# A change to a kernel

A Trainium2 kernel in raw Bass. Each change is traced through the code before it is run; then its result is given, and at the end why.

## The inputs

From the reference program:

~~~python
kernel_name = 'mk_xattn_ffn_d4_seqx_r4_4601e8'
~~~

The reference program's inputs, by name, type and shape:

~~~text
x: float32 [8, 512, 256]
ctx_1024: float32 [8, 512, 256]
mask_BxS2_if0: int32 [8, 512]
mask_Bx1x1xS2_bf1: bool [8, 1, 1, 512]
L0_xattn_Wk: float32 [256, 256]
L0_xattn_bk: float32 [256]
L0_xattn_Wv: float32 [256, 256]
L0_xattn_bv: float32 [256]
L0_xattn_Wq: float32 [256, 256]
L0_xattn_bq: float32 [256]
L0_xattn_Woff: float32 [80, 256]
L0_xattn_boff: float32 [80]
L0_xattn_Wo: float32 [256, 256]
L0_xattn_bo: float32 [256]
L0_ffn_router_w: float32 [256, 14]
L0_ffn_w1: float32 [14, 256, 512]
L0_ffn_b1: float32 [14, 512]
L0_ffn_w2: float32 [14, 512, 256]
L0_ffn_b2: float32 [14, 256]
L1_xattn_Wq: float32 [256, 256]
L1_xattn_bq: float32 [256]
L1_xattn_Wk: float32 [256, 256]
L1_xattn_bk: float32 [256]
L1_xattn_Wv: float32 [256, 256]
L1_xattn_bv: float32 [256]
L1_xattn_Wo: float32 [256, 256]
L1_xattn_bo: float32 [256]
L1_ffn_w1: float32 [1024, 256]
L1_ffn_b1: float32 [1024]
L1_ffn_w2: float32 [256, 1024]
L1_ffn_b2: float32 [256]
L2_xattn_W_Q: float32 [256, 1024]
L2_xattn_W_K: float32 [256, 1024]
L2_xattn_W_V: float32 [256, 1024]
L2_xattn_W_O: float32 [1024, 256]
L2_ffn_W_r: float32 [256, 256]
L2_ffn_W_k: float32 [256, 256]
L2_ffn_W_v: float32 [256, 256]
L2_ffn_mu_r: float32 [256]
L2_ffn_mu_k: float32 [256]
L3_xattn_Wq: float32 [256, 256]
L3_xattn_bq: float32 [256]
L3_xattn_Wk: float32 [256, 256]
L3_xattn_bk: float32 [256]
L3_xattn_Wv: float32 [256, 256]
L3_xattn_bv: float32 [256]
L3_xattn_Wo: float32 [256, 256]
L3_xattn_bo: float32 [256]
L3_ffn_g1: float32 [256]
L3_ffn_w_qkv: float32 [256, 768]
L3_ffn_w_o: float32 [256, 256]
L3_ffn_g2: float32 [256]
L3_ffn_w_router: float32 [256, 8]
L3_ffn_w1: float32 [8, 256, 512]
L3_ffn_w2: float32 [8, 512, 256]
~~~

## The kernel

This version passes the check below. Parts that the changes do not touch are left out, as marked.

~~~python
from contextlib import ExitStack
import concourse.bass as bass
from concourse import mybir
F32 = mybir.dt.float32
BF16 = mybir.dt.bfloat16
I32 = mybir.dt.int32
U32 = mybir.dt.uint32
ACT = mybir.ActivationFunctionType
ALU = mybir.AluOpType
AX_X = mybir.AxisListType.X
P = 128
B, S, D = 8, 512, 256
QT = S // P
TILES = B * QT
DK = D // P
# ... lines 16 to 32 left out
        self.nT = sb("normed_T", [P, DK, B * S])
# ... lines 34 to 49 left out
def batch_cols(b):
    return bass.ds(b * S, S)
# ... lines 52 to 73 left out
def norm_stage(nc, C, keep=None, gain=None, layer=True, src=None):
    src = C.x if src is None else src
    uid = C.n
    with ExitStack() as ctx:
# ... lines 78 to 85 left out
        turned = [ctx.enter_context(nc.psum_tensor(f"turned{i}_{uid}", [P, S], F32)) for i in range(2 * DK)]
# ... lines 87 to 89 left out
        with nc.Block() as block:
# ... lines 91 to 156 left out
            def _(act):
                for n in range(norms):
                    rms = gain is not None and n == norms - 1
                    act.wait_ge(var_ready, n + 1)
                    nc.scalar.activation(std[:], sq[:], ACT.Sqrt, bias=C.eps[:, int(rms):int(rms) + 1]).then_inc(std_ready, 1)
# ... lines 162 to 176 left out
def wide_attention_stage(nc, C, w):
    uid = C.n
    HD, HG = 64, 2
    G = H // HG
    U = HG * QT
    with ExitStack() as ctx:
# ... lines 183 to 187 left out
        w_g = {m: sb(f"w_{m}_group", [P, DK, P]) for m in "qk"}
# ... lines 189 to 197 left out
        ps_p, ps_s, ps_t = psum("ps_proj", 2), psum("ps_scores", 2), psum("ps_turned", 2)
# ... lines 199 to 206 left out
        def steps(eng, project, first, second, group, output, vector=False):
            project(0, 0, 0)
            for s in range(2):
                first(0, 0, 0, s)
            def units(b, g, u, following):
                for s in range(U):
                    if s == U - 2 and following is not None and not vector:
                        project(*following, 1 - u)
                    if vector:
                        second(b, g, u, s)
                    if s < U - 2:
                        first(b, g, u, s + 2)
                    elif following is not None:
                        first(*following, 1 - u, s + 2 - U)
                    if not vector:
                        second(b, g, u, s)
                if vector and following is not None:
                    project(*following, 1 - u)
                group(b, g, u)
            def batch(b, last):
                with eng.Fori(0, G // 2 - 1) as pair:
                    for u in range(2):
                        units(b, pair * 2 + u, u, (b, pair * 2 + (u + 1)))
                units(b, G - 2, 0, (b, G - 1))
                units(b, G - 1, 1, None if last else (b + 1, 0))
                output(b)
            with eng.Fori(0, B - 1) as b:
                batch(b, False)
            batch(B - 1, True)
        none = lambda *a: None
        with nc.Block() as block:
# ... lines 238 to 243 left out
            def _(pool):
                pool.wait_ge(weights, 64)
                with pool.Fori(0, B) as b:
                    pool.wait_ge(v_projected, b * G)
                    nc.gpsimd.tensor_copy(kv_chunk[:], C.ctxT[:, :, batch_cols(b)]).then_inc(kv_staged, 1)
# ... lines 249 to 253 left out
            def _(pe):
                pe.wait_ge(weights, 64)
                def project(b, g, u):
                    n = b * G + g
                    pe.wait_ge(w_staged, (n + 1) * 2)
                    pe.wait_ge(qk_ready, n)
                    if not isinstance(b, int) or b:
                        pe.wait_ge(out_taken, (b - 1 if isinstance(g, int) and g == 0 else b) * QT)
                    pe.wait_ge(kv_staged, b + 1)
                    for i in range(DK):
                        nc.tensor.matmul(ps_p[0][:], w_g["q"][:, i, :], C.nT[:, i, batch_cols(b)], start=(i == 0),
                                         stop=(i == DK - 1))
                    for i in range(DK):
                        ins = nc.tensor.matmul(ps_p[1][:], w_g["k"][:, i, :], kv_chunk[:, i, :], start=(i == 0),
                                               stop=(i == DK - 1))
                    ins.then_inc(projected, 1)
                    pe.wait_ge(v_ready, n)
                    for t in range(QT):
                        for i in range(DK):
                            ins = nc.tensor.matmul(ps_v[:, t * P:(t + 1) * P], kv_chunk[:, i, t * P:(t + 1) * P],
                                                   w_all["v"][:, i, bass.ds(g * P, P)], start=(i == 0), stop=(i == DK - 1))
                    ins.then_inc(v_projected, 1)
# ... lines 276 to 302 left out
                def output(b):
                    pe.wait_ge(heads_copied, (b + 1) * G)
                    pe.wait_ge(qk_ready, (b + 1) * G + (0 if isinstance(b, int) else 1))
                    for t in range(QT):
                        pe.wait_ge(out_taken, b * QT + max(t - 1, 0))
                        for c in range(G):
                            ins = nc.tensor.matmul(ps_p[t % 2][:, :D], headsT[:, c, t * P:(t + 1) * P], wo[:, c, :],
                                                   start=(c == 0), stop=(c == G - 1))
                        ins.then_inc(out_ready, 1)
                steps(pe, project, first, second, group, output)
            @block.scalar
            def _(act):
                def project(b, g, u):
                    act.wait_ge(projected, b * G + g + 1)
                    nc.scalar.activation(q[u][:], ps_p[0][:], ACT.Copy, scale=float(HD) ** -0.5)
                    nc.scalar.activation(k[u][:], ps_p[1][:], ACT.Copy)
                    act.drain().then_inc(qk_ready, 1)
# ... lines 320 to 324 left out
                def second(b, g, u, s):
# ... lines 326 to 329 left out
                    nc.scalar.activation(probsT[h][:, :, t * P:(t + 1) * P],
                                         ps_t[s % 2][:].rearrange("p (c q) -> p c q", c=QT), ACT.Copy).then_inc(copied, 1)
                def group(b, g, u):
                    n = b * G + g
                    act.wait_ge(summed, n + 1)
                    nc.scalar.activation(headsT[:, bass.ds(g, 1), :].rearrange("p g t -> p (g t)") if not isinstance(g, int)
                                         else headsT[:, g, :], ps_o[:], ACT.Copy).then_inc(heads_copied, 1)
                steps(act, project, first, second, group, none)
            @block.vector
            def _(dve):
                def project(b, g, u):
                    dve.wait_ge(v_projected, b * G + g + 1)
                    nc.vector.tensor_copy(v[u][:], ps_v[:].rearrange("p (t c) -> p t c", t=QT)).then_inc(v_ready, 1)
# ... lines 343 to 355 left out
                def output(b):
                    for t in range(QT):
                        dve.wait_ge(out_ready, b * QT + t + 1)
                        x_tile = C.x[:, b * QT + t, :]
                        nc.vector.tensor_tensor(x_tile, x_tile, ps_p[t % 2][:, :D], ALU.add).then_inc(out_taken, 1)
# ... lines 361 to 368 left out
def channel_mix_stage(nc, C, w):
    with ExitStack() as ctx:
        sb, psum = stage_tensors(nc, ctx, C.n)
        wr, wk, wv = (sb(n, [P, DK, D]) for n in ("w_r", "w_k", "w_v"))
        mu, rest = sb("mu", [P, 2, DK]), sb("one_less_mu", [P, 2, DK])
# ... lines 374 to 380 left out
        with nc.Block() as block:
            @block.sync
            def _(sp):
                for to, of in ((wr, w["r"]), (wk, w["k"]), (wv, w["v"])):
                    sp.dma_start(to[:], of.rearrange("(c p) n -> p c n", p=P)).then_inc(weights, 16)
                sp.dma_start(mu[:], w["mu"]).then_inc(weights, 16)
            @block.vector
            def _(dve):
# ... lines 389 to 392 left out
                with dve.Fori(0, B // 2) as pair:
                    for u in range(2):
# ... lines 395 to 406 left out
                        for c in range(DK):
                            dve.wait_ge(k_ready, b * DK + c + 1)
                            bank = ps_k[u * DK + c]
# ... lines 410 to 456 left out
def router_stage(nc, C, w, experts, share, capacity=None, add=None):
    E, N = experts, TILES * experts
    BITS = 30
    with ExitStack() as ctx:
# ... lines 461 to 474 left out
            before, zeros = sb("before", [P, E, TILES]), sb("zeros", [P, TILES])
# ... lines 476 to 478 left out
        turned, taken, less_max, exp_ready = C.sem("turned"), C.sem("taken"), C.sem("less_max"), C.sem("exp_ready")
# ... lines 480 to 487 left out
        with nc.Block() as block:
            @block.sync
            def _(sp):
                for to, of in loads:
                    sp.dma_start(to[:], of).then_inc(weights, 16)
# ... lines 493 to 496 left out
            def _(act):
                act.wait_ge(zeroed, 1)
                with act.Fori(0, B // 2) as pair:
                    for u in range(2):
                        b = pair * 2 + u
                        act.wait_ge(logitsT_ready, b + 1)
                        nc.scalar.activation(logitsT[:E, u, :], ps_l[u][:E, :], ACT.Copy).then_inc(logitsT_copied, 1)
# ... lines 504 to 506 left out
            def _(pe):
                pe.wait_ge(weights, 16 * len(loads))
                with pe.Fori(0, B // 2) as pair:
                    for u in range(2):
# ... lines 511 to 517 left out
                        pe.wait_ge(taken, pair * 2)
# ... lines 519 to 531 left out
            def _(dve):
                dve.wait_ge(weights, 16 * len(loads))
                with dve.Fori(0, B // 2) as pair:
                    for u in range(2):
                        b = pair * 2 + u
                        dve.wait_ge(turned, b + 1)
                        nc.vector.tensor_copy(logits[:, bass.ds(b * QT, QT), :],
                                              ps_t[u][:].rearrange("p (t e) -> p t e", t=QT)[:, :, :E]).then_inc(taken, 1)
# ... lines 540 to 621 left out
def quantised_stage(nc, C, w):
    F = 1024
    FK = F // P
    with ExitStack() as ctx:
# ... lines 626 to 662 left out
        def bias(dve, b, scale, inv, tmp):
# ... lines 664 to 671 left out
        with nc.Block() as block:
# ... lines 673 to 685 left out
            def _(dve):
# ... lines 687 to 703 left out
                nc.vector.tensor_reduce(top[:], C.nT[:].rearrange("p c t -> p (c t)"), AX_X, ALU.max).then_inc(top_ready, 1)
# ... lines 705 to 763 left out
            def _(act):
                act.wait_ge(w_turned, 1)
                nc.scalar.activation(w1T[:, 0, :], ps_w[0][:], ACT.Copy).then_inc(w_copied, 1)
                act.wait_ge(w_turned, 2)
                nc.scalar.activation(w1T[:, 1, :], ps_w[0][:], ACT.Copy).then_inc(w_copied, 1)
                for i in range(2):
                    act.wait_ge(w_turned, 3 + i)
                    nc.scalar.activation(w2T[:, 4 * i:4 * i + 4, :].rearrange("p c d -> p (c d)"), ps_w[0][:],
                                         ACT.Copy).then_inc(w_copied, 1)
                act.wait_ge(n_scaled, 1)
                for c in range(DK):
                    with act.Fori(0, B // 2) as pair:
                        for u in range(2):
                            b = pair * 2 + u
                            act.wait_ge(n_ready, pair * 2 + c * B)
                            nc.scalar.activation(relu_n[:, u, :], C.nT[:, c, batch_cols(b)], ACT.Relu,
                                                 scale=r_in[:, 0:1]).then_inc(relu_ready, 1)
                act.wait_ge(scales_ready, 1)
                with act.Fori(0, B) as b:
                    for f in range(FK):
# ... lines 784 to 788 left out
                        nc.scalar.activation(relu_h[:, f % 2, :], ps_h[f % 4][:], ACT.Relu, scale=q_scale[:, f:f + 1],
                                             bias=q_bias[:, f:f + 1]).then_inc(relu2_ready, 1)
            @block.tensor
            def _(pe):
# ... lines 793 to 808 left out
                def hidden(b, f, ready):
# ... lines 810 to 812 left out
                    ins.then_inc(ready, 1)
# ... lines 814 to 844 left out
def deformable_stage(nc, C, w):
    HD, ROWS = D // H, S + 1
    N = H * NK
    HALF = H // 2
    NH = HALF * NK
    PAIR = 4 * HD
    with ExitStack() as ctx:
# ... lines 852 to 855 left out
        bkv, bq, bo = sb("b_kv", [P, 2 * D]), sb("b_q", [P, D]), sb("b_o", [P, D])
# ... lines 857 to 900 left out
        with nc.Block() as block:
            @block.sync
            def _(sp):
                for to, of in loads:
                    sp.dma_start(to[:], of).then_inc(loaded, 16)
# ... lines 906 to 910 left out
                with sp.Fori(0, B // 2) as pair:
                    for u in range(2):
                        b = pair * 2 + u
                        sp.wait_ge(kv_taken, (b + 1) * QT)
                        for t in range(QT):
                            for ahead in range(2):
                                sp.dma_start(table_of(u, ahead)[t * P:(t + 1) * P],
# ... lines 918 to 943 left out
            def _(act):
                act.wait_ge(loaded, 16 * len(loads))
                def prepare(b):
                    act.wait_ge(q_ready, b * QT)
                    act.wait_ge(kv_ready, b * QT)
                    nc.scalar.activation(kv_chunk[:], C.ctxT[:, :, batch_cols(b)], ACT.Copy)
                    nc.scalar.activation(n_chunk[:], C.nT[:, :, batch_cols(b)], ACT.Copy)
                    act.drain().then_inc(staged, 1)
                    for c in range(DK):
                        act.wait_ge(qT_ready, b * DK + c + 1)
                        nc.scalar.activation(qT[:, c, :], ps_qT[c][:], ACT.Identity, bias=bq_col[:, c:c + 1]) \
                            .then_inc(qT_taken, 1)
                def batch(b, more):
                    for half in range(2 * QT):
                        act.wait_ge(shifted, b * (2 * QT) + half + 1)
                        nc.scalar.activation(score[:], score[:], ACT.Exp).then_inc(exp_ready, 1)
                        if more and half == QT - 1:
# ... lines 961 to 966 left out
            def _(pe):
# ... lines 968 to 971 left out
                def headsT_before(b):
                    return 0 if isinstance(b, int) and b == 0 else (b - 1) * DK
# ... lines 974 to 1004 left out
                def output(b):
                    for c in range(DK):
                        pe.wait_ge(sampled, b + 1)
                        for t in range(QT):
                            ins = nc.tensor.transpose(ps_qT[c][:, t * P:(t + 1) * P], heads[:, t, c * P:(c + 1) * P],
                                                      C.ident[:])
                        ins.then_inc(headsT_turned, 1)
                    for t in range(QT):
                        pe.wait_ge(headsT_copied, (b + 1) * DK)
                        pe.wait_ge(out_taken, b * QT + t)
                        for c in range(DK):
                            ins = nc.tensor.matmul(ps_o[0][:, :D], headsT[:, c, t * P:(t + 1) * P], wo[:, c, :],
                                                   start=(c == 0), stop=(c == DK - 1))
                        ins.then_inc(out_ready, 1)
                prepare(0)
                with pe.Fori(0, B - 1) as b:
                    prepare(b + 1)
                    output(b)
                output(B - 1)
            @block.vector
            def _(dve):
# ... lines 1026 to 1037 left out
                def prepare(b, u, n):
                    now = bass.ds(b, 1)
                    dve.wait_ge(table_written[u], n * (32 * QT))
                    for t in range(QT):
# ... lines 1042 to 1044 left out
                        nc.vector.tensor_tensor(q[u][:, t, :], ps_q[t % 2][:, :D], bq[:], ALU.add).then_inc(q_taken, 1)
# ... lines 1046 to 1056 left out
                    nc.vector.tensor_scalar(whole[:], pos[:], inv_length[:, now], ROUND, ALU.mult, ALU.add)
                    dve.drain()
                    nc.vector.tensor_scalar(whole[:], whole[:], -ROUND, neg_length[:, now], ALU.add, ALU.mult)
# ... lines 1060 to 1062 left out
                    nc.vector.tensor_scalar(over[:], pos[:], 0.0, length[:, now], ALU.is_lt, ALU.mult)
# ... lines 1064 to 1072 left out
                    nc.vector.tensor_tensor(whole[:], whole[:], over[:], ALU.subtract)
                    dve.drain()
                    nc.vector.tensor_tensor(pos[:], pos[:], whole[:], ALU.subtract)
# ... lines 1076 to 1081 left out
                def batch(b, u, n, more):
                    for t in range(QT):
                        tile = b * QT + t
                        for half in range(2):
# ... lines 1086 to 1088 left out
                            by = lambda m: m[u][:, t, own].unsqueeze(2).broadcast_to([P, NH, 2 * HD])
                            nc.vector.tensor_tensor(lo[:], pairs[:, :, :2 * HD], by(w_lo), ALU.mult)
                            nc.vector.tensor_tensor(hi[:], pairs[:, :, 2 * HD:], by(w_hi), ALU.mult)
# ... lines 1092 to 1105 left out
                            nc.vector.tensor_tensor(score[:], score[:], per_head, ALU.subtract)
# ... lines 1107 to 1121 left out
                        if t + 2 < QT or more:
                            nc.vector.tensor_copy(index_tile[t % 2][:], index[:, (t + 2) % QT, :]).then_inc(index_ready, 1)
                        if t == 1 and more:
# ... lines 1125 to 1146 left out
def stacked_attention_stage(nc, C, w, cross=True, causal=False, rope=False, biased=False, masked=False, res=None):
    res = C.x if res is None else res
    uid = C.n
    HD = D // H
    HH, HQ = H // DK, H // DK // 2
    U = HQ * QT
    BLOCKS = {"q": ((0, 0, 3, True), (3, 1, 2, True), (5, 2, 1, True)),
              "k": ((0, 0, 3, False), (3, 0, 2, False), (5, 0, 1, False))}
    MAX_PARTS = 2
    MAX_ROW = 6 * HD + int(masked)
    ROWS = MAX_ROW + MAX_PARTS
# ... lines 1158 to 1164 stand in the diff
        names = ["q", "k", "v"] + (["q_swap", "k_swap"] if rope else [])
        W = {m: sb(f"w_{m}", [P, DK, D]) for m in names}
        wo = sb("w_o", [P, DK, D])
        kv_chunk = sb("kv_chunk", [P, DK, S])
        full = {m: sb(f"{m}_full", [P, S]) for m in "qk"}
        rest = sb("rest", [P, S])
        parts = {m: sb(f"{m}_parts", [P, 3, S], BF16) for m in "qk"}
        stack = {m: [sb(f"{m}_stack{c}", [P, HH, S], BF16) for c in range(DK)] for m in "qk"}
        v = [sb(f"v{c}", [P, QT, HH, VW]) for c in range(DK)]
        parts_dram = {m: [nc.dram_tensor(f"{m}_parts_dram{c}_{uid}", [3, HD, HH, S], BF16, kind="Internal").ap()
                          for c in range(DK)] for m in "qk"}
# ... lines 1176 to 1182 left out
        if rope:
            cos, sin = sb("cos", [P, S]), sb("sin", [P, S])
            turn = sb("turn", [P, S])
        if biased:
            bq, bk = sb("b_q", [P, DK]), sb("b_k", [P, DK])
# ... lines 1188 to 1194 left out
        ps_p, ps_s, ps_t = psum("ps_proj", 2), psum("ps_scores", 2), psum("ps_scores_T", 2)
# ... lines 1196 to 1198 left out
        q_projected, k_projected, v_projected = C.sem("q_projected"), C.sem("k_projected"), C.sem("v_projected")
        taken0, taken1, v_ready = C.sem("bank0_taken"), C.sem("bank1_taken"), C.sem("v_ready")
        full_ready, q_split, k_split = C.sem("full_ready"), C.sem("q_split"), C.sem("k_split")
        written = [C.sem(f"parts_written{c}") for c in range(DK)]
# ... lines 1203 to 1205 left out
        scored_T, exp_done, roped = C.sem("scored_T"), C.sem("exp_done"), C.sem("roped")
# ... lines 1207 to 1211 left out
        if rope:
            loads += [(cos, w["cos"]), (sin, w["sin"])]
        if biased:
            loads += [(bq, w["bq"]), (bk, w["bk"]),
# ... lines 1216 to 1221 left out
            return (t + 1) * P if causal else S
        def first_query(t):
            return t * P if causal else 0
        def turns(b, g):
# ... lines 1226 to 1249 stand in the diff
        with nc.Block() as block:
            @block.sync
            def _(sp):
                for to, of in loads:
                    sp.dma_start(to[:], of).then_inc(weights, 16)
# ... lines 1255 to 1273 stand in the diff
                    sp.wait_ge(written[c], writes)
                    for m in "qk":
                        for row, part, n, over in BLOCKS[m]:
                            rows = stack[m][c][row * HD:(row + n) * HD, own, :]
                            of = parts_dram[m][c][part:part + n if not over else part + 1, :, own, :] \
                                .rearrange("i d h t -> i d (h t)")
                            if over:
                                of = of.broadcast_to([n, HD, HQ * S])
                            sp.dma_start(rows, of).then_inc(stacked[g], 16)
# ... lines 1283 to 1289 stand in the diff
                    if ahead is not None:
                        quads = sp.snap(ahead[0] * 4 + ahead[1] + 1)
                    if now is None:
                        stack_quad(0, ahead[1], 96)
                        stack_quad(0, ahead[1] + 2, 96)
                    elif not (isinstance(now[0], int) and now[0] == B - 1):
                        sp.wait_ge(scored_T, done)
                        stack_quad(now[0] + 1, now[1], writes)
                    if ahead is not None:
                        c, x = ahead[1] // 2, ahead[1] % 2
                        sp.wait_ge(max_split, quads)
                        for i in range(MAX_PARTS):
                            sp.dma_start(stack["q"][c][MAX_ROW + i:MAX_ROW + i + 1, x * HQ:(x + 1) * HQ, :],
                                         max_parts[x][:, i, :]).then_inc(max_stacked[x], 16)
                none = lambda *a: None
                steps(sp, project, none, quad, none)
# ... lines 1306 to 1326 stand in the diff
                pe.wait_ge(prepared, 1)
                pe.wait_ge(cleared, 10)
                pe.sem_inc(summed, 1)
                def matmuls(bank, m, c, rhs, done):
                    for i in range(DK):
                        ins = nc.tensor.matmul(bank[:], W[m][:, i, c * P:(c + 1) * P], rhs(i), start=(i == 0),
# ... lines 1333 to 1356 stand in the diff
                            ins = nc.tensor.matmul(ps_p[0][:, t * P:(t + 1) * P], kv_chunk[:, i, t * P:(t + 1) * P],
                                                   W["v"][:, i, c * P:(c + 1) * P], start=(i == 0), stop=(i == DK - 1))
                    ins.then_inc(v_projected, 1)
# ... lines 1360 to 1395 left out
                def turn_outputs(b, g):
                    m = b * 4 + g
                    pe.wait_ge(copied, m + 1)
                    pe.wait_ge(max_split, turns(b, g))
                    pe.wait_ge(normalised, m)
# ... lines 1401 to 1407 stand in the diff
                        if ahead is not None:
# ... lines 1409 to 1414 stand in the diff
                        m = ahead[0] * 4 + ahead[1]
                        pe.wait_ge(maxed, (m + 1) * U + 1)
                        if now is not None:
                            pe.wait_ge(normalised, now[0] * 4 + now[1])
                        pe.wait_ge(max_split, m)
                        nc.tensor.transpose(ps_m[:, :P], neg_max[ahead[1] % 2][:], C.ident[:]).then_inc(max_turned, 1)
                    if now is not None:
                        sums(*now, QT - 1)
                def output(b, at0, at1):
                    taken = (taken0, taken1)
                    turn_outputs(b, 3)
                    for c in range(DK):
                        pe.wait_ge(taken[c], (at0, at1)[c])
                        pe.wait_ge(normalised, (b + 1) * 4)
                        for t in range(QT):
                            ins = nc.tensor.transpose(ps_p[c][:, t * P:(t + 1) * P], heads[:, t, c * P:(c + 1) * P],
                                                      C.ident[:])
                        ins.then_inc(turned, 1)
                    for t in range(QT):
                        pe.wait_ge(headsT_ready, b + 1)
                        pe.wait_ge(taken[t % 2], (at0, at1)[t % 2] + 1 + t // 2)
                        for c in range(DK):
                            ins = nc.tensor.matmul(ps_p[t % 2][:, :D], headsT[:, c, t * P:(t + 1) * P], wo[:, c, :],
                                                   start=(c == 0), stop=(c == DK - 1))
                        ins.then_inc(out_ready, 1)
                none = lambda *a: None
                steps(pe, project, values, quad, output)
            @block.scalar
# ... lines 1443 to 1470 stand in the diff
                    m = b * 4 + g
                    for u in range(U):
                        i, h = u // HQ, u % HQ
                        act.wait_ge(scored_T, m * U + u + 1)
                        if h == 0:
                            act.wait_ge(summed, m * QT + i)
                        q0 = first_query(i)
# ... lines 1478 to 1483 stand in the diff
                        act.wait_ge(turned, b * DK + c + 1)
                        nc.scalar.activation(headsT[:, c, :], ps_p[c][:], ACT.Copy).then_inc((taken0, taken1)[c], 1)
                    act.drain().then_inc(headsT_ready, 1)
                none = lambda *a: None
                steps(act, project, none, quad, output)
            @block.vector
            def _(dve):
                dve.wait_ge(weights, 16 * len(loads))
                if masked:
                    nc.vector.tensor_scalar(mask[:], mask_in[:], 1.0, -NEG, ALU.subtract, ALU.mult)
                if biased:
                    nc.vector.tensor_scalar(bq[:], bq[:], scale, None, ALU.mult)
# ... lines 1496 to 1499 left out
                for c in range(DK):
                    for m in "qk":
                        nc.vector.memset(stack[m][c][6 * HD:6 * HD + 4], 1.0).then_inc(cleared, 1)
                    nc.vector.memset(v[c][:, :, :, HD + 1:], 0.0).then_inc(cleared, 1)
                    nc.vector.memset(v[c][:, :, :, HD:HD + 1], 1.0).then_inc(cleared, 1)
# ... lines 1505 to 1523 stand in the diff
                    if biased:
                        by = bv[:, c * P:(c + 1) * P].rearrange("p (h d) -> p h d", h=HH).unsqueeze(1) \
                            .broadcast_to([P, QT, HH, HD])
                        nc.vector.tensor_tensor(v[c][:, :, :, :HD], of, by, ALU.add).then_inc(v_ready, 1)
                    else:
                        nc.vector.tensor_copy(v[c][:, :, :, :HD], of).then_inc(v_ready, 1)
                    dve.drain().then_inc(taken0, 1)
                def normalise(b, g):
                    dve.wait_ge(outs_turned, b * 4 + g + 1)
                    of = ps_m[:].rearrange("p (t h w) -> p t h w", h=HQ, t=QT)
                    nc.vector.reciprocal(recip[:], of[:, :, :, HD])
                    dve.drain()
# ... lines 1536 to 1545 stand in the diff
                            for t in range(QT):
# ... lines 1547 to 1552 stand in the diff
                        dve.wait_ge(max_stacked[x], (b * DK + g // 2) * (16 * MAX_PARTS))
                        nc.vector.tensor_copy(max_parts[x][:, 0, :], ps_m[:U, :P])
                        dve.drain()
                        nc.vector.tensor_tensor(max_parts[x][:, 1, :], ps_m[:U, :P], max_parts[x][:, 0, :], ALU.subtract)
                        dve.drain().then_inc(max_split, 1)
                def output(b, at0, at1):
                    normalise(b, 3)
                    for t in range(QT):
                        dve.wait_ge(out_ready, b * QT + t + 1)
                        x_tile = res[:, b * QT + t, :]
                        taken = (taken0, taken1)[t % 2]
                        if biased:
                            nc.vector.tensor_tensor(added[:], ps_p[t % 2][:, :D], bo[:], ALU.add).then_inc(taken, 1)
                            dve.drain()
                            nc.vector.tensor_tensor(x_tile, x_tile, added[:], ALU.add)
                            dve.drain()
                        else:
                            nc.vector.tensor_tensor(x_tile, x_tile, ps_p[t % 2][:, :D], ALU.add).then_inc(taken, 1)
                steps(dve, project, values, quad, output)
    C.end_stage()
def sparse_experts_stage(nc, C, weights, experts, share, func, R, SLOTS, picks, lower, b2=None):
# ... lines 1574 to 1578 left out
    WIDTH = W1 + W2 + (FK if b2 is not None else 0)
    with ExitStack() as ctx:
# ... lines 1581 to 1599 left out
        b2_e = [sb(f"b2_{u}", [P, D]) for u in range(2)] if b2 is not None else None
# ... lines 1601 to 1616 left out
        PER_W = 16 * (2 if b2 is not None else 1)
# ... lines 1618 to 1620 left out
        with nc.Block() as block:
# ... lines 1622 to 1643 left out
            def _(pool):
# ... lines 1645 to 1665 left out
                def fetch(s, u):
# ... lines 1667 to 1671 left out
                    if b2 is not None:
# ... lines 1673 to 1695 left out
            def _(pe):
                pe.wait_ge(loaded, 16)
                pe.wait_ge(marked, 1)
                of = marks[:].rearrange("p e t -> p (e t)")
                nc.tensor.matmul(ps_h[0][:, :N], below[:], of, start=True, stop=True)
                nc.tensor.matmul(ps_h[1][:, :N], C.ones[:], of, start=True, stop=True).then_inc(counted, 1)
# ... lines 1702 to 1713 left out
                def turn(s, u, n):
# ... lines 1715 to 1720 left out
                def slot(s, u, n, more):
# ... lines 1722 to 1729 left out
                    if more:
                        turn(s + 1, 1 - u, n + u)
# ... lines 1732 to 1738 left out
                turn(0, 0, 0)
# ... lines 1740 to 1745 left out
            def _(act):
                with act.Fori(0, B // 2) as pair:
                    for u in range(2):
                        b = pair * 2 + u
                        act.wait_ge(scattered[u], pair * (16 * QT * picks))
                        for t in range(QT):
                            act.wait_ge(turned, b * QT + t + 1)
                            nc.scalar.activation(rows[u][:, t, :], ps_x[t % 2][:, :D], ACT.Copy).then_inc(copied, 1)
                def copy_in(s, u):
                    act.wait_ge(in_turned, s + 1)
                    for c in range(DK):
                        nc.scalar.activation(slot_T[u][:, c, :], ps_x[c][:, :R_ROWS], ACT.Copy).then_inc(in_copied, 1)
                def slot(s, u, n, more):
                    act.wait_ge(w_got[u], (n + 1) * PER_W)
                    act.wait_ge(out_ready, n * (2 * R))
                    for f in range(FK):
                        act.wait_ge(hid_ready, s * FK + f + 1)
                        nc.scalar.activation(hidden[u][:, f, :], ps_h[f][:, :R_ROWS], func,
                                             bias=w_e[u][:, W1 + W2 + f:W1 + W2 + f + 1] if b2 is not None else 0.0) \
                            .then_inc(hid_acted, 1)
                    if more:
# ... lines 1767 to 1774 left out
            def _(dve):
# ... lines 1776 to 1840 left out
                with dve.Fori(0, B // 2) as pair:
                    for u in range(2):
                        b = pair * 2 + u
                        dve.wait_ge(turned, pair * (2 * QT))
                        nc.vector.tensor_copy(chunk[u][:], C.nT[:, :, batch_cols(b)]).then_inc(chunk_ready, 1)
# ... lines 1846 to 1873 left out
def build(nc, d, stages=None):
    with ExitStack() as ctx:
        C = Core(nc, ctx, d)
# ... lines 1877 to 1904 left out
        steps = {
# ... lines 1906 to 1978 left out
~~~

## The check

Each version is built for the chip and then run in the instruction-level simulator with its race detector on. The run must end, and the outputs must be finite and agree with the reference within bounds. A version can fail by a data race, a semaphore race, a deadlock, NaN or inf, wrong values, a read of memory that it has not written, or a refusal by the build. The simulator fills memory that was never written with NaN and refuses most reads of bytes that still belong to an earlier tile.

## Change 1, to the kernel above

~~~diff
--- before.py
+++ after.py
@@ -1158,7 +1158,7 @@
     VW = SLOT
     scale = float(HD) ** -0.5
     kvT = C.ctxT if cross else C.nT
-    USES0, USES1 = (3, 2) if rope else (2, 1)
+    USES = 2 if rope else 1
     STACKS = 6 + int(masked)
     with ExitStack() as ctx:
         sb, psum = stage_tensors(nc, ctx, uid)
@@ -1226,24 +1226,27 @@
             return min(b * 4 + g + 3, B * 4) if isinstance(b, int) else b * 4 + g + 3
         def steps(eng, project, values, quad, output):
             for c in range(DK):
-                project(0, c, USES0 * c, USES1 * c)
-                values(0, c, USES0 * c)
-            quad(None, (0, 0))
-            quad(None, (0, 1))
+                for m in "qk":
+                    project(0, c, USES * c, USES * c, m)
+            values(0, 0, DK * USES)
+            quad(None, (0, 0), {})
+            quad(None, (0, 1), {})
             def batch(b, last):
-                more = 0 if last else 1
-                per0, per1 = DK * USES0 + 3, DK * USES1 + 3
-                at0, at1 = DK * USES0 + b * per0, DK * USES1 + b * per1
-                for c in range(DK):
-                    if more:
-                        project(b + 1, c, at0 + c * USES0, at1 + c * USES1)
-                    for x in range(2):
-                        g = 2 * c + x
-                        ahead = (b, g + 2) if g < 2 else ((b + 1, g - 2) if more else None)
-                        quad((b, g), ahead)
-                    if more:
-                        values(b + 1, c, at0 + c * USES0)
-                output(b, at0 + more * DK * USES0, at1 + more * DK * USES1)
+                at0, at1 = DK * USES + 1 + b * (DK * USES + 5), DK * USES + b * (DK * USES + 3)
+                if last:
+                    beside = ({}, {3: lambda: values(b, 1, at0)}, {}, {})
+                    at_output = at0 + 1, at1
+                else:
+                    def projection(c, before0, before1):
+                        return {u: (lambda m=m: project(b + 1, c, before0, before1, m)) for u, m in ((3, "q"), (7, "k"))}
+                    beside = (projection(0, at0, at1),
+                              {3: lambda: values(b, 1, at0 + USES)},
+                              projection(1, at0 + USES + 1, at1 + USES),
+                              {3: lambda: values(b + 1, 0, at0 + (2 * USES + 1))})
+                    at_output = at0 + (2 * USES + 2), at1 + 2 * USES
+                for g in range(4):
+                    quad((b, g), (b, g + 2) if g < 2 else (None if last else (b + 1, g - 2)), beside[g])
+                output(b, *at_output)
             with eng.Fori(0, B - 1) as b:
                 batch(b, False)
             batch(B - 1, True)
@@ -1255,19 +1258,15 @@
                 sp.wait_ge(cleared, 10)
                 if masked:
                     sp.wait_ge(prepared, 1)
-                def project(b, c, at0, at1):
+                def project(b, c, at0, at1, m):
                     before = sp.to_reg(b * (16 * STACKS))
                     halves = sp.to_reg(b * DK + c + 1)
-                    sp.wait_ge(q_split, halves)
-                    if not (isinstance(b, int) and b == 0):
+                    sp.wait_ge(q_split if m == "q" else k_split, halves)
+                    if m == "q" and not (isinstance(b, int) and b == 0):
                         sp.wait_ge(stacked[2 * c], before)
                         sp.wait_ge(stacked[2 * c + 1], before)
-                    for m in "qk":
-                        if m == "k":
-                            sp.wait_ge(k_split, halves)
-                        for i in range(3):
-                            sp.dma_start(parts_dram[m][c][i].rearrange("d h t -> h d t"), parts[m][:, i, :]) \
-                                .then_inc(written[c], 16)
+                    for i in range(3):
+                        sp.dma_start(parts_dram[m][c][i].rearrange("d h t -> h d t"), parts[m][:, i, :]).then_inc(written[c], 16)
                 def stack_quad(b, g, writes):
                     c, x = g // 2, g % 2
                     own = slice(x * HQ, (x + 1) * HQ)
@@ -1283,7 +1282,9 @@
                     if masked:
                         sp.dma_start(stack["k"][c][6 * HD:6 * HD + 1, own, :],
                                      mask[:, batch_cols(b)].unsqueeze(1).broadcast_to([1, HQ, S])).then_inc(stacked[g], 16)
-                def quad(now, ahead):
+                def quad(now, ahead, beside):
+                    for work in beside.values():
+                        work()
                     if now is not None:
                         done = sp.snap((now[0] * 4 + now[1] + 1) * U)
                         writes = sp.snap((now[0] + 2) * 96)
@@ -1306,21 +1307,23 @@
             @block.gpsimd
             def _(pool):
                 pool.wait_ge(weights, 16 * len(loads))
-                def project(b, c, at0, at1):
-                    if c == 0:
+                def project(b, c, at0, at1, m):
+                    if c == 1 and m == "q":
                         pool.wait_ge(v_projected, b * DK)
                         nc.gpsimd.tensor_copy(kv_chunk[:], kvT[:, :, batch_cols(b)]).then_inc(kv_staged, 1)
                     n = b * DK + c
-                    for m, split in (("q", q_split), ("k", k_split)):
-                        pool.wait_ge(full_ready, 2 * n + (1 if m == "q" else 2))
-                        nc.gpsimd.tensor_tensor(rest[:], full[m][:], parts[m][:, 0, :], ALU.subtract)
-                        pool.drain()
-                        nc.gpsimd.tensor_copy(parts[m][:, 1, :], rest[:])
-                        pool.drain()
-                        nc.gpsimd.tensor_tensor(parts[m][:, 2, :], rest[:], parts[m][:, 1, :], ALU.subtract)
-                        pool.drain().then_inc(split, 1)
+                    pool.wait_ge(full_ready, 2 * n + (1 if m == "q" else 2))
+                    nc.gpsimd.tensor_tensor(rest[:], full[m][:], parts[m][:, 0, :], ALU.subtract)
+                    pool.drain()
+                    nc.gpsimd.tensor_copy(parts[m][:, 1, :], rest[:])
+                    pool.drain()
+                    nc.gpsimd.tensor_tensor(parts[m][:, 2, :], rest[:], parts[m][:, 1, :], ALU.subtract)
+                    pool.drain().then_inc(q_split if m == "q" else k_split, 1)
+                def quad(now, ahead, beside):
+                    for work in beside.values():
+                        work()
                 none = lambda *a: None
-                steps(pool, project, none, none, none)
+                steps(pool, project, none, quad, none)
             @block.tensor
             def _(pe):
                 pe.wait_ge(weights, 16 * len(loads))
@@ -1333,24 +1336,21 @@
                                                stop=(i == DK - 1))
                     if done is not None:
                         ins.then_inc(done, 1)
-                def project(b, c, at0, at1):
-                    of_n = lambda i: C.nT[:, i, batch_cols(b)]
-                    of_kv = lambda i: kvT[:, i, batch_cols(b)]
+                def project(b, c, at0, at1, m):
+                    cols = C.nT if m == "q" else kvT
+                    of = lambda i: cols[:, i, batch_cols(b)]
+                    ready = q_projected if m == "q" else k_projected
+                    use = int(m == "k")
+                    if rope:
+                        pe.wait_ge(taken0, at0 + use)
+                        pe.wait_ge(taken1, at1 + use)
+                        matmuls(ps_p[0], m, c, of, None)
+                        matmuls(ps_p[1], m + "_swap", c, of, ready)
+                    else:
+                        pe.wait_ge(*((taken1, at1) if use else (taken0, at0)))
+                        matmuls(ps_p[use], m, c, of, ready)
+                def values(b, c, at0):
                     pe.wait_ge(taken0, at0)
-                    if rope:
-                        pe.wait_ge(taken1, at1)
-                        matmuls(ps_p[0], "q", c, of_n, None)
-                        matmuls(ps_p[1], "q_swap", c, of_n, q_projected)
-                        pe.wait_ge(taken0, at0 + 1)
-                        pe.wait_ge(taken1, at1 + 1)
-                        matmuls(ps_p[0], "k", c, of_kv, None)
-                        matmuls(ps_p[1], "k_swap", c, of_kv, k_projected)
-                    else:
-                        matmuls(ps_p[0], "q", c, of_n, q_projected)
-                        pe.wait_ge(taken1, at1)
-                        matmuls(ps_p[1], "k", c, of_kv, k_projected)
-                def values(b, c, at0):
-                    pe.wait_ge(taken0, at0 + USES0 - 1)
                     pe.wait_ge(kv_staged, b + 1)
                     for t in range(QT):
                         for i in range(DK):
@@ -1401,7 +1401,7 @@
                     for t in range(QT):
                         ins = nc.tensor.transpose(ps_m[:, t * P:(t + 1) * P], outs[:, t * P:(t + 1) * P], C.ident[:])
                     ins.then_inc(outs_turned, 1)
-                def quad(now, ahead):
+                def quad(now, ahead, beside):
                     for u in range(U):
                         if now is not None:
                             scores_T(*now, u)
@@ -1409,6 +1409,8 @@
                             scores(*ahead, u)
                         if now is not None and u == HQ - 1 and now[1]:
                             turn_outputs(now[0], now[1] - 1)
+                        if u in beside:
+                            beside[u]()
                         if now is not None and u % HQ == 1 and u > HQ:
                             sums(*now, u // HQ - 1)
                     if ahead is not None:
@@ -1443,28 +1445,27 @@
             def _(act):
                 act.wait_ge(prepared, 1)
                 act.sem_inc(exp_done, 1)
-                def project(b, c, at0, at1):
+                def project(b, c, at0, at1, m):
                     n = b * DK + c
-                    for i, (m, ready, by, bank, taken) in enumerate((("q", q_projected, scale, 0, taken0),
-                                                                     ("k", k_projected, 1.0, 1, taken1))):
-                        split = q_split if m == "q" else k_split
-                        act.wait_ge(split, n)
-                        if c or not (isinstance(b, int) and b == 0):
-                            act.wait_ge(written[1 - c], (b + c) * 96)
-                        if rope:
-                            act.wait_ge(roped, 2 * n + i + 1)
-                            nc.scalar.activation(parts[m][:, 0, :], full[m][:], ACT.Copy).then_inc(full_ready, 1)
-                        else:
-                            act.wait_ge(ready, n + 1)
-                            args = dict(scale=by, bias=(bq if m == "q" else bk)[:, c:c + 1] if biased else 0.0)
-                            nc.scalar.activation(full[m][:], ps_p[bank][:], ACT.Identity, **args)
-                            nc.scalar.activation(parts[m][:, 0, :], ps_p[bank][:], ACT.Identity, **args).then_inc(taken, 1)
-                            act.drain().then_inc(full_ready, 1)
+                    i = int(m == "k")
+                    act.wait_ge(k_split if i else q_split, n)
+                    if c or not (isinstance(b, int) and b == 0):
+                        act.wait_ge(written[1 - c], (b + c) * 96)
+                    if rope:
+                        act.wait_ge(roped, 2 * n + i + 1)
+                        nc.scalar.activation(parts[m][:, 0, :], full[m][:], ACT.Copy).then_inc(full_ready, 1)
+                    else:
+                        act.wait_ge(k_projected if i else q_projected, n + 1)
+                        args = dict(scale=1.0 if i else scale, bias=(bk if i else bq)[:, c:c + 1] if biased else 0.0)
+                        nc.scalar.activation(full[m][:], ps_p[i][:], ACT.Identity, **args)
+                        nc.scalar.activation(parts[m][:, 0, :], ps_p[i][:], ACT.Identity, **args) \
+                            .then_inc(taken1 if i else taken0, 1)
+                        act.drain().then_inc(full_ready, 1)
                 def copy_outputs(b, g):
                     act.wait_ge(summed, (b * 4 + g + 1) * QT + 1)
                     act.wait_ge(outs_turned, b * 4 + g)
                     nc.scalar.activation(outs[:], ps_o[:], ACT.Copy).then_inc(copied, 1)
-                def quad(now, ahead):
+                def quad(now, ahead, beside):
                     if now is None:
                         return
                     b, g = now
@@ -1478,6 +1479,8 @@
                         nc.scalar.activation(exps[i % 2][:, h, q0:], ps_t[u % 2][:, q0:], ACT.Exp).then_inc(exp_done, 1)
                         if u == HQ - 1 and g:
                             copy_outputs(b, g - 1)
+                        if u in beside:
+                            beside[u]()
                 def output(b, at0, at1):
                     copy_outputs(b, 3)
                     for c in range(DK):
@@ -1505,19 +1508,19 @@
                     nc.vector.memset(neg_max[c][:], 0.0).then_inc(cleared, 1)
                 dve.drain()
                 dve.sem_inc(maxed, 1)
-                def project(b, c, at0, at1):
+                def project(b, c, at0, at1, m):
                     if rope:
                         n = b * DK + c
-                        for i, (m, ready, by) in enumerate((("q", q_projected, scale), ("k", k_projected, 1.0))):
-                            dve.wait_ge(ready, n + 1)
-                            dve.wait_ge(q_split if m == "q" else k_split, n)
-                            nc.vector.scalar_tensor_tensor(out=full[m][:], in0=ps_p[0][:], scalar=by, in1=cos[:],
-                                                           op0=ALU.mult, op1=ALU.mult).then_inc(taken0, 1)
-                            nc.vector.scalar_tensor_tensor(out=turn[:], in0=ps_p[1][:], scalar=by, in1=sin[:],
-                                                           op0=ALU.mult, op1=ALU.mult).then_inc(taken1, 1)
-                            dve.drain()
-                            nc.vector.tensor_tensor(full[m][:], full[m][:], turn[:], ALU.add).then_inc(roped, 1)
-                            dve.drain()
+                        dve.wait_ge(q_projected if m == "q" else k_projected, n + 1)
+                        dve.wait_ge(q_split if m == "q" else k_split, n)
+                        by = scale if m == "q" else 1.0
+                        nc.vector.scalar_tensor_tensor(out=full[m][:], in0=ps_p[0][:], scalar=by, in1=cos[:],
+                                                       op0=ALU.mult, op1=ALU.mult).then_inc(taken0, 1)
+                        nc.vector.scalar_tensor_tensor(out=turn[:], in0=ps_p[1][:], scalar=by, in1=sin[:],
+                                                       op0=ALU.mult, op1=ALU.mult).then_inc(taken1, 1)
+                        dve.drain()
+                        nc.vector.tensor_tensor(full[m][:], full[m][:], turn[:], ALU.add).then_inc(roped, 1)
+                        dve.drain()
                 def values(b, c, at0):
                     dve.wait_ge(v_projected, b * DK + c + 1)
                     of = ps_p[0][:].rearrange("p (t h d) -> p t h d", t=QT, h=HH)
@@ -1536,10 +1539,13 @@
                     to = heads[:, :, g * HQ * HD:(g + 1) * HQ * HD].rearrange("p t (h d) -> p t h d", h=HQ)
                     nc.vector.tensor_tensor(to, of[:, :, :, :HD], recip[:].unsqueeze(3).broadcast_to([P, QT, HQ, HD]),
                                             ALU.mult).then_inc(normalised, 1)
-                def quad(now, ahead):
+                def quad(now, ahead, beside):
                     if now is not None and now[1] and ahead is None:
                         normalise(now[0], now[1] - 1)
-                    if ahead is not None:
+                    if ahead is None:
+                        for work in beside.values():
+                            work()
+                    else:
                         b, g = ahead
                         m, x = b * 4 + g, g % 2
                         for h in range(HQ):
@@ -1547,6 +1553,8 @@
                                 dve.wait_ge(scored, m * U + h * QT + t + 1)
                                 nc.vector.tensor_reduce(neg_max[x][:, h * QT + t:h * QT + t + 1],
                                                         ps_s[t % 2][:, :keys(t)], AX_X, ALU.max, negate=True).then_inc(maxed, 1)
+                                if h * QT + t in beside:
+                                    beside[h * QT + t]()
                             if h == 1 and now is not None and now[1]:
                                 normalise(now[0], now[1] - 1)
                         dve.wait_ge(max_turned, m + 1)
~~~

### Trace

1. Hunks, in order.
- `USES0, USES1` become one `USES` (2 with rope, else 1).
- `steps`: projections split per `m`; `values(0,1)` leaves the prologue; work is hung on quads through `beside`; new `at0`, `at1` bases for `taken0`, `taken1` (banks `ps_p[0]`, `ps_p[1]`).
- SP `project` per `m` (`q_split`, `k_split`, `stacked`, `parts_dram`, `written`); its quad runs `beside` first.
- Pool: `kv_chunk` is staged in project c=1, m="q"; a quad is added.
- PE: `project` per `m`, `values` waits plain `at0`, `beside` at u.
- ACT: `project` per `m`, `beside` after the exp.
- DVE: `project` per `m`, `beside` after the reduce of index h*QT+t.

2. Sizes. The constant 96 is 16 x 6, for six part DMAs. `max_parts` and the 6*HD row must fit 128 partitions, and the memset of `6 * HD` must start legally; HD=16 gives row 96. Then H=16, HH=8, HQ=4, U=16. Keys 3 and 7 are below U, so every `beside` entry is reached on PE, ACT and DVE. `u % HQ == 1 and u > HQ` gives sums at u=5, 9, 13, apart from 3 and 7.

3. Does the `taken0` base match the increments? Without rope, the prologue has q(0,0) waiting 0, q(0,1) waiting 1, values(0,0) waiting DK*USES=2; the total is then 3. `at0 = DK * USES + 1` at b=0 is 3. Batch 0: q(1,0) waits 3, values(0,1) waits `at0 + USES`=4, q(1,1) waits `at0 + USES + 1`=5, values(1,0) waits `at0 + (2 * USES + 1)`=6, output waits `at0 + (2 * USES + 2)`=7. Output adds one ACT copy and tiles t=0, 2, so it ends at 10. Batch 1: 3 + 7 = 10. Middle b=3: 24, and 3+3*7=24. Last b=7: at0=52, values(7,1) waits 52, output waits 53. These agree.

4. `taken1` without rope: the prologue gives 2; each batch adds 2 projections and 3 in output, 5 in all, and DK*USES+3=5. k(1,0) waits 2, k(1,1) waits 3, output waits 4. It agrees. With rope, USES=2: q waits at, k waits at+`use`, and each DVE project adds one to each semaphore. Prologue `taken0` is 4+1=5=at0; batch 0 runs 5, 6, values 7, then 8, 9, values 10, output 11, ending 14 = 5+9. It agrees. Because every use of bank 0 waits for the previous use, increments from ACT and DVE cannot swap; there is no ambiguous count.

5. Is `kv_chunk` overwritten before values(b,1) has read it? Pool restages in project(b+1,1,"q") after `pool.wait_ge(v_projected, b * DK)` with b+1, so 2(b+1). values(b,1) is the increment number 2b+2 and was issued in quad (b,1); the restaging belongs to quad (b,2). values(b+1,0), in quad (b,3), waits `kv_staged` b+2. For b=0, staging occurs in project(0,1,"q"), before values(0,0), with `v_projected` at 0. Pool calls the values lambda on `none`, which takes any arguments. Closed.

6. Is `v[c]` overwritten while sums still read it? v[1] for batch b is written in quad (b,1); its last readers are the sums of (b-1,3). DVE waits `v_projected`, incremented by a matmul issued after those sums. MATMULs complete in program order according to the Trainium skill's TensorE page, so that increment covers the sums. v[0] for b+1 is written in quad (b,3), after the sums of (b,1). The opposite direction needs `v_ready` in the sums, which is left out: a threshold b*DK+g//2+1 works in the new order (2b+1 is reached in quad (b-1,3)), while (b+1)*DK would stall quad (b,0). Those lines are left out and cannot settle it.

7. `full`, `parts` and the splits. The sequence is q n, k n, q n+1. ACT waits split n and `written[1 - c] >= (b + c) * 96`. For project(b+1,0): `written[1]` at (b+1)*96, from project(b,1). For project(b+1,1): `written[0]` at (b+2)*96, from quad (b,0) on SP. `full_ready` 2n+1 and 2n+2 and `roped` 2n+i+1 keep their order. With rope DVE rewrites `full[m]` only after split n, and Pool signals split after reading `full[m]`. Pool writes parts 1 and 2 after `full_ready`, which follows the ACT waits. Closed.

8. SP and `parts_dram`. project(b+1,c,"q") waits `stacked[2c]` and `stacked[2c+1]` for (b+1)*16*STACKS, meaning batches 0..b, all issued earlier. The "k" call runs directly after "q" on the same queue with no `stack_quad` between, so the wait still covers k's DRAM bytes. stack_quad(b+1,g) waits (b+2)*96; for g=0 project(b+1,0) has just been issued, for g=2 project(b+1,1). For the prologue both pairs are issued before the first quad, so 96 is reached.

9. Can SP, now held until u=7, starve PE? SP in quad (b,0) waits k_split, which needs PE at u=7, ACT and Pool. PE in quad (b,0) uses stack (b,0) with its max rows from SP quad (b-1,2), and scores (b,2) with `stack_quad(b,2)` from SP quad (b-1,2). PE quad (b,2) uses scores (b+1,0) from SP quad (b,0) and max rows of (b,2) from the same. PE quad (b,3) uses data from SP quad (b,1). Nothing PE needs before u=7 comes later on SP. For b=0 the prologue stacks g=0, 2, 1, 3. No cycle.

10. ACT and DVE inside a quad. In quad (b,2), ACT at u=3 finishes exp 3, runs `copy_outputs(b, 1)`, then waits `q_projected`. PE at u=3 issues scores_T, scores, `turn_outputs(b, 1)` (waits `copied`, provided just before) and then the projection. Its `max_split` threshold 4b+1+3=4b+4 was reached at the end of DVE quad (b,1). DVE at index 3 needs scores 3, already issued, then `q_projected` or `v_projected`. `normalise` stays after index 7 and needs only the u=3 turn. At u=7 the same pattern holds for k. DVE waits `max_stacked[x]` for the previous quad of that parity, issued two SP quads earlier.

11. The `ahead is None` branch on DVE occurs only for g=2, 3 of the last batch, where `beside` is empty; values(7,1) sits at g=1 with ahead (7,3), so it runs at index 3. The ACT early return for `now is None` also meets only `{}`. `lambda m=m` binds each m, so no late-binding fault.

12. Stack reuse: stack_quad(b+1,g) still waits `scored_T` at (4b+g+1)*U. Output transposes into `ps_p` wait values from steps 3 and 4. SP calls `to_reg` in eight projections instead of four; the Trainium skill does not say how many registers exist, and the earlier quads already take several snaps each. Left as a small risk.

13. Weighing. No printed line gives a fault. The riskiest new access is the later write of v[1] and reuse of `kv_chunk`, closed by `pool.wait_ge(v_projected, b * DK)` and PE order before `v_projected`. The remaining doubt is the unseen `v_ready` threshold in the sums and register use on SP. The forecast is a pass.

Verdict before the run: it passes the check (chance of passing: 82 in 100).

### Result

The version passed the check.

## Why change 1 passed

A near version failed with a data race:

~~~text
RaceCondition: Single-core race (core 0)
WRITE(v0_90) without proper synchronization with prior op READ(v0_90) which is PE instruction #1395, but this WRITE is only synchronized with PE instructions through #1390.
Prior Instruction I-5735 :  PE Matmult wait:S[exp_done_117]>=R[PE_tmp_5724] out=[dt.float32@ps_out0_90_set:[[512, 32], [1, 512]]] in=[dt.float32@exps0_90_set:[[2048, 128], [1, 512]], dt.float32@v0_90_set+128:[[1024, 128], [1, 32]]] start_tensor_calc=True stop_tensor_calc=False tile_size=(128, 32) tile_position=(0, 0) 
[cut]
~~~

From that version to this one (the hunks that bear on the fault; 3 others are left out):

~~~diff
--- before.py
+++ after.py
@@ -1228,23 +1228,24 @@
             for c in range(DK):
                 for m in "qk":
-                    project(0, c, USES0 * c, USES1 * c, m)
-                values(0, c, USES0 * c)
+                    project(0, c, USES * c, USES * c, m)
+            values(0, 0, DK * USES)
             quad(None, (0, 0), {})
             quad(None, (0, 1), {})
             def batch(b, last):
-                more = 0 if last else 1
-                per0, per1 = DK * USES0 + 3, DK * USES1 + 3
-                at0, at1 = DK * USES0 + b * per0, DK * USES1 + b * per1
+                at0, at1 = DK * USES + 1 + b * (DK * USES + 5), DK * USES + b * (DK * USES + 3)
+                if last:
+                    beside = ({}, {3: lambda: values(b, 1, at0)}, {}, {})
+                    at_output = at0 + 1, at1
+                else:
+                    def projection(c, before0, before1):
+                        return {u: (lambda m=m: project(b + 1, c, before0, before1, m)) for u, m in ((3, "q"), (7, "k"))}
+                    beside = (projection(0, at0, at1),
+                              {3: lambda: values(b, 1, at0 + USES)},
+                              projection(1, at0 + USES + 1, at1 + USES),
+                              {3: lambda: values(b + 1, 0, at0 + (2 * USES + 1))})
+                    at_output = at0 + (2 * USES + 2), at1 + 2 * USES
                 for g in range(4):
-                    c = g // 2
-                    uses0, uses1 = at0 + c * USES0, at1 + c * USES1
-                    if not more:
-                        beside = {}
-                    elif g % 2 == 0:
-                        beside = {3: lambda: project(b + 1, c, uses0, uses1, "q"), 7: lambda: project(b + 1, c, uses0, uses1, "k")}
-                    else:
-                        beside = {3: lambda: values(b + 1, c, uses0)}
-                    quad((b, g), (b, g + 2) if g < 2 else ((b + 1, g - 2) if more else None), beside)
-                output(b, at0 + more * DK * USES0, at1 + more * DK * USES1)
+                    quad((b, g), (b, g + 2) if g < 2 else (None if last else (b + 1, g - 2)), beside[g])
+                output(b, *at_output)
             with eng.Fori(0, B - 1) as b:
                 batch(b, False)
@@ -1308,5 +1309,5 @@
                 pool.wait_ge(weights, 16 * len(loads))
                 def project(b, c, at0, at1, m):
-                    if c == 0 and m == "q":
+                    if c == 1 and m == "q":
                         pool.wait_ge(v_projected, b * DK)
                         nc.gpsimd.tensor_copy(kv_chunk[:], kvT[:, :, batch_cols(b)]).then_inc(kv_staged, 1)
~~~

The easiest place to break is the DVE write of `v[c]` while PE sums still read the old values. `values` waits only for `v_projected`, so it covers only PE work issued before that increment.

The near version ran `values(b + 1, c, uses0)` at u=3 of quad (b, 2c+1). The sums of that same quad come at u=5, 9, 13 and after the loop, and they still read `v[c]`. Its message fits: the write to `v0` was ordered only through PE #1390, while PE #1395 reads `v0_90_set+128`. With a row of 1024 = 4 x 8 x 32, offset 128 is head 4, the first head of g=1.

Here `values(b + 1, 0, ...)` sits in quad (b,3), whose sums read `v[1]`; the last readers of `v[0]` are the sums of (b,1). `values(b, 1, ...)` sits in quad (b,1), whose sums read `v[0]`; `v[1]` was last read in (b-1,3). Those reads precede the `v_projected` matmul on PE. The Trainium skill's TensorE page says MATMULs complete in program order, and the message's "through #1390" counts the same way.

`kv_chunk` moves with it: restaging at c=1 waits 2(b+1), the count that values(b,1) reaches in the quad before.

On a chip. No chip run of this version is shown, and a pass in the simulator leaves that open.

The trace in hindsight. The forecast was right. Step 6 decided it: it asks who last reads `v[0]` and `v[1]` and closes both through `v_projected`. Step 5 does the same for `kv_chunk`, and steps 3 and 4 recount correctly (7 per batch on `taken0` without rope, 9 with it). Step 2 assumed HD=16; the printed row of 1024 and offset 128 agree with it. Step 6 left the unseen `v_ready` threshold open, and step 12 left SP register use open; the pass settles both for this build and simulator run.

To carry over. When a producer is moved among pipelined steps, find the last reader of the buffer it overwrites and check that the semaphore increment the writer waits for proves that reader complete, as an increment on a later matmul does for an earlier matmul, and is not merely in the same step.
